# A change to a kernel

A Trainium2 kernel in raw Bass. Each change is traced through the code before it is run; then its result is given, and at the end why.

## The inputs

From the reference program:

~~~python
kernel_name = 'mk_gnn_preln_d1_gnn_r8_a946c1'
~~~

The reference program's inputs, by name, type and shape:

~~~text
x: float32 [12500, 256]
src: int32 [212500]
dst: int32 [212500]
L0_gnn_g0: float32 [256]
L0_gnn_b0: float32 [256]
L0_gnn_W1a: float32 [256, 256]
L0_gnn_b1a: float32 [256]
L0_gnn_g1: float32 [256]
L0_gnn_bt1: float32 [256]
L0_gnn_W1b: float32 [256, 256]
L0_gnn_b1b: float32 [256]
L0_gnn_W2a: float32 [256, 256]
L0_gnn_b2a: float32 [256]
L0_gnn_g2: float32 [256]
L0_gnn_bt2: float32 [256]
L0_gnn_W2b: float32 [256, 256]
L0_gnn_b2b: float32 [256]
~~~

## The kernel

This version passes the check below. Lines that stand in the diff are not repeated here, as marked.

~~~python
from contextlib import ExitStack
import concourse.bass as bass
from concourse import mybir
P = 128
N = 12500
D = 256
E = 212500
KC = D // P
LN_EPS = 1e-5
BN_EPS = 1e-5
NB = (N + P - 1) // P
NPAD = NB * P
# ... lines 13 to 18 stand in the diff
TAIL = E - (NG - 1) * GE
NS = NG + NB - 1
R = 4
RW = 272
NC_G = (NG + P - 1) // P
F32 = mybir.dt.float32
I32 = mybir.dt.int32
ALU = mybir.AluOpType
ACT = mybir.ActivationFunctionType
def build(nc, x, src, dst, g0, b0, W1a, b1a, g1, bt1, W1b, b1b, W2a, b2a, g2, bt2, W2b, b2b, out):
    tables = [nc.dram_tensor(f"node_rows_{i}", (NPAD, D), F32, kind="Internal").ap() for i in range(2)]
    layers = [(W1a, b1a, g1, bt1, W1b, b1b), (W2a, b2a, g2, bt2, W2b, b2b)]
    ctx = ExitStack()
    with ctx:
        def sb(name, shape, dt=F32):
            return ctx.enter_context(nc.sbuf_tensor(name, shape, dt))
        def pb(name, shape):
# ... lines 36 to 45 stand in the diff
        onehot = sb("onehot", [P, 2, G, P])
        iota_row = sb("iota_row", [P, P])
        part_col = sb("part_col", [P, 1])
        ident = sb("ident", [P, P])
        ones = sb("ones", [P, P])
        block_start = sb("block_start", [P, NB])
        block_starts_next = sb("block_starts_next", [P, NB - 1])
        walk_iota = sb("walk_iota", [P, NS])
        group_no = sb("group_no", [P, NC_G])
        group_dst_i = sb("group_dst_i", [P, NC_G], I32)
        group_dst = sb("group_dst", [P, NC_G])
        passed = sb("passed", [P, NB - 1])
        first_block = sb("first_block", [P, NC_G])
# ... lines 59 to 78 stand in the diff
        bn_shift = sb("bn_shift", [P, KC])
        bn_var = sb("bn_var", [P, KC])
        bn_root = sb("bn_root", [P, KC])
# ... lines 82 to 88 stand in the diff
        agg_ps = [pb(f"agg_ps{i}", [P, 512]) for i in range(2)]
# ... lines 90 to 96 stand in the diff
        setup_done = sem("setup_done")
        setup_products = sem("setup_products")
        walk_ready = sem("walk_ready")
        ln_step = sem("ln_step")
        waits_passed = sem("waits_passed")
        newton_step = sem("newton_step")
        ln_measured = sem("ln_measured")
        ln_scaled = sem("ln_scaled")
        ln_rooted = sem("ln_rooted")
        bn_rooted = sem("bn_rooted")
# ... lines 107 to 123 stand in the diff
        bn_step = sem("bn_step")
        bn_inverted = sem("bn_inverted")
        bn_fold = sem("bn_fold")
        act_ready = sem("act_ready")
        y_done = sem("y_done")
        y_biased = sem("y_biased")
        y_out = sem("y_out")
# ... lines 131 to 141 stand in the diff
            first = (NCH - 1) * CH * P
            cut = first + (CH - 1) * P
            return ((dram[first:cut, :].rearrange("(k p) f -> p k f", p=P), sbuf[:, 0:CH - 1, :]),
                    (dram[cut:N, :], sbuf[0:LAST, CH - 1, :]))
        def x_slot(i):
# ... lines 147 to 175 stand in the diff
                sp.dma_start(group_dst_i[0:n, c:c + 1], firsts.rearrange("(p j) -> p j", j=1),
                             allow_slow_non_contiguous=True).then_inc(edges_loaded, 16)
            for i, (wa, _, _, _, wb, bb) in enumerate(layers):
                sp.dma_start(w_a[i][:, :, :], wa.rearrange("(k p) f -> p k f", p=P)).then_inc(consts_loaded, 16)
                sp.dma_start(w_b[i][:, :, :], wb.rearrange("(k p) f -> p k f", p=P)).then_inc(consts_loaded, 16)
                sp.dma_start(bias_b[i][:, :], bb.partition_broadcast(P)).then_inc(consts_loaded, 16)
# ... lines 182 to 220 stand in the diff
            def load_again(c, i):
                sp.dma_start(x_slot(i), dram_chunk(x, c)).then_inc(x_again[i], 16)
            load_again(0, 0)
            load_again(1, 1)
            with sp.Fori(0, NCH // 2 - 2) as i:
                for j in range(2):
                    sp.wait_ge(y_out, i * (2 * CH) + (NB + (j + 1) * CH))
                    sp.dma_start(dram_chunk(out, i * 2 + j), chunk_of(i * 2 + j)).then_inc(out_stored, 16)
                    load_again(i * 2 + (j + 2), j)
            for c in range(NCH - 4, NCH):
                sp.wait_ge(y_out, NB + (c + 1) * CH)
                if c < NCH - 1:
                    sp.dma_start(dram_chunk(out, c), chunk_of(c)).then_inc(out_stored, 16)
                if c == NCH - 4:
                    load_again(NCH - 2, 0)
                if c == NCH - 3:
                    for dram, sbuf in short_chunk(x, x_slot(1)):
                        sp.dma_start(sbuf, dram).then_inc(x_again[1], 16)
            for dram, sbuf in short_chunk(out, chunk_of(NCH - 1)):
                sp.dma_start(dram, sbuf).then_inc(out_stored, 16)
# ... lines 241 to 249 stand in the diff
            pool.iota(block_start[:, :], [[P, NB]], base=0, channel_multiplier=0, allow_small_or_imprecise_dtypes=True)
            pool.iota(group_no[:, :], [[P, NC_G]], base=0, channel_multiplier=1, allow_small_or_imprecise_dtypes=True)
            pool.iota(walk_iota[:, :], [[1, NS]], base=0, channel_multiplier=0, allow_small_or_imprecise_dtypes=True)
            pool.memset(ones[:, :], 1.0)
            pool.memset(degree[:, :], 1.0)
# ... lines 255 to 276 stand in the diff
            mm.then_inc(setup_products, 1)
            pe.wait_ge(setup_done, 7 + 2 * NC_G)
            for c in range(NC_G):
                mm = pe.matmul(set_ps[0:1, c * P:(c + 1) * P], group_step[:, c:c + 1], ident[:, :],
                               start=(c == 0), stop=(c == NC_G - 1), skip_group_check=True)
            mm.then_inc(setup_products, 1)
            def transpose_block(n, par):
                pe.wait_ge(node_major_ready, n + 1)
                pe.wait_ge(transpose_read, n + 1)
                for k in range(KC):
                    mm = pe.transpose(tr_ps[par][:, k * P:(k + 1) * P], node_major[:, par, k * P:(k + 1) * P], ident[:, :])
                mm.then_inc(transposed, 1)
            with pe.Fori(0, NB // 2) as i:
                for j in range(2):
                    transpose_block(i * 2 + j, j)
            pe.wait_ge(bn_step, BN + 1)
            for v in range(2):
                for k in range(KC):
                    mm = pe.matmul(set_ps[:, (v * KC + k) * P:(v * KC + k + 1) * P], ones[:, :], diag[:, v, k, :],
                                   start=(v + k == 0), stop=(v + k == KC), skip_group_check=True)
# ... lines 297 to 305 stand in the diff
                    for t in range(G):
                        mm = pe.matmul(agg_ps[par][:, 0:width], onehot[:, par, t, :],
# ... lines 308 to 336 stand in the diff
                        m = i * 2 + (layer * NB + j)
                        pe.wait_ge(act_ready, m + 1)
                        pe.wait_ge(y_biased, m + 1)
                        for k in range(KC):
                            mm = pe.matmul(mm_ps[j][:, 0:D], feat_major[:, j, k, :], w_b[layer][:, k, :],
                                           start=(k == 0), stop=(k == KC - 1))
                        mm.then_inc(y_done, 1)
# ... lines 344 to 385 stand in the diff
                    copy_block(i * 2 + j, i * 2 + j, j)
            act.wait_ge(consts_loaded, 16 * CONST_DMAS)
# ... lines 388 to 423 stand in the diff
                        for k in range(KC):
# ... lines 425 to 437 stand in the diff
            dve.sem_inc(sums_added, 2)
            dve.sem_inc(transpose_read, 2)
            dve.sem_inc(y_biased, 2)
            def inverse_root(r, half, var, root, before, done):
                dve.reciprocal(r, root).then_inc(newton_step, 1)
                dve.wait_ge(newton_step, before + 1)
                dve.scalar_tensor_tensor(half, var, -0.5, r, ALU.mult, ALU.mult).then_inc(newton_step, 1)
                dve.wait_ge(newton_step, before + 2)
# ... lines 446 to 484 stand in the diff
            setup(dve.tensor_scalar(block_starts_next[:, :], block_start[:, 0:NB - 1], float(P), None, ALU.add))
            setup(dve.tensor_copy(group_dst[:, :], group_dst_i[:, :]))
            for c in range(NC_G):
                dve.wait_ge(setup_done, done)
                setup(dve.tensor_scalar(passed[:, :], block_starts_next[:, :], group_dst[:, c:c + 1], 0.0,
                                        ALU.is_le, ALU.add, accum_out=first_block[:, c:c + 1]))
            dve.wait_ge(setup_done, done)
            setup(dve.scalar_tensor_tensor(group_step[:, :], group_no[:, :], 0.0, first_block[:, :], ALU.is_gt, ALU.mult))
            dve.wait_ge(setup_done, done)
            setup(dve.tensor_tensor(group_step[:, :], group_step[:, :], group_no[:, :], ALU.add))
            dve.wait_ge(setup_done, done)
            for c in range(NC_G):
                setup(dve.tensor_scalar(reached[:, c, :], walk_iota[:, :], group_step[:, c:c + 1], None, ALU.is_ge))
            dve.wait_ge(setup_products, 1)
            setup(dve.tensor_scalar(step_group[:, :], set_ps[0:1, 0:NS], -1.0, None, ALU.add))
# ... lines 500 to 509 stand in the diff
                measure(lambda k: tr_ps[par][:, k * P:(k + 1) * P], b, width).then_inc(transpose_read, 1)
            with dve.Fori(0, NB // 2 - 1) as i:
                for j in range(2):
                    measure_h(i * 2 + j, j, P)
            measure_h(NB - 2, 0, P)
# ... lines 515 to 521 stand in the diff
                dve.tensor_scalar(bn_var[:, :], bn_mv[:, :, 1], BN_EPS, None, ALU.add).then_inc(bn_step, 1)
                dve.wait_ge(bn_rooted, which + 1)
                inverse_root(bn_rstd[:, :], bn_half[:, :], bn_var[:, :], bn_root[:, :], 3 * (NCH + which), bn_inverted)
                dve.wait_ge(bn_inverted, which + 1)
                dve.tensor_tensor(bn_scale[:, :], bn_rstd[:, :], gamma, ALU.mult).then_inc(bn_step, 1)
                dve.wait_ge(bn_step, base + 3)
                dve.scalar_tensor_tensor(bn_shift[:, :], bn_mv[:, :, 0], -1.0, bn_scale[:, :], ALU.mult, ALU.mult
                                         ).then_inc(bn_fold, 1)
                dve.wait_ge(bn_fold, which + 1)
                dve.tensor_tensor(bn_shift[:, :], bn_shift[:, :], beta, ALU.add).then_inc(bn_step, 1)
                dve.wait_ge(bn_step, base + 4)
            dve.wait_ge(consts_loaded, 16 * CONST_DMAS)
            dve.wait_ge(transpose_read, NB + 2)
            scale_and_shift(0, vec[:, 0, :], vec[:, 1, :])
            for v, column in enumerate((bn_scale, bn_shift)):
                for k in range(KC):
                    ins = dve.tensor_scalar(diag[:, v, k, :], ident[:, :], column[:, k:k + 1], None, ALU.mult)
            ins.then_inc(bn_step, 1)
            dve.wait_ge(setup_products, 3)
            dve.tensor_copy(affine_rows[:, :, :].rearrange("p v f -> p (v f)"), set_ps[:, :]).then_inc(setup_done, 1)
            done += 1
# ... lines 543 to 549 stand in the diff
                        block_start[:, bass.ds(b, 1)],
# ... lines 551 to 596 stand in the diff
                        par, b = u % 2, i * (2 * CH) + u
                        if layer == 1 and u == 0:
                            dve.wait_ge(x_again[0], i * 16 + 16)
                        if layer == 1 and u == CH:
                            dve.wait_ge(x_again[1], x_odd)
                        dve.wait_ge(y_done, b + (first + 3))
                        dve.tensor_tensor(pre_relu[:, par, :], mm_ps[par][:, 0:D], bias_b[layer][:, :], ALU.add
                                          ).then_inc(y_biased, 1)
                        dve.wait_ge(y_biased, b + (first + 3))
                        if layer == 0:
                            dve.tensor_scalar(block_of(b), pre_relu[:, par, :], 0.0, None, ALU.max).then_inc(y_out, 1)
                        else:
                            dve.scalar_tensor_tensor(block_of(b), pre_relu[:, par, :], 0.0, x_slot(u // CH)[:, u % CH, :],
                                                     ALU.max, ALU.add).then_inc(y_out, 1)
                with dve.Fori(0, NCH // 2 - 1) as i:
                    finish(i, i * 16 + 16)
                finish(NCH // 2 - 1, (NCH // 2 + 1) * 16)
            for layer in range(2):
                walk(layer)
                dense(layer)
_INS = ["x", "src", "dst"] + [f"L0_gnn_{n}" for n in
                              ("g0", "b0", "W1a", "b1a", "g1", "bt1", "W1b", "b1b", "W2a", "b2a", "g2", "bt2", "W2b", "b2b")]
def kernel(**inputs):
    import numpy as np
    import concourse.bacc as bacc
    from concourse.bass_utils import run_bass_kernel_spmd
    nc = bacc.Bacc("TRN2", target_bir_lowering=False, num_devices=1)
    arrays, aps = {}, []
    for name in _INS:
        a = np.ascontiguousarray(inputs[name])
        arrays[f"in_{name}"] = a
        aps.append(nc.dram_tensor(f"in_{name}", a.shape, mybir.dt.from_np(a.dtype), kind="ExternalInput").ap())
    out = nc.dram_tensor("out_0", (N, D), F32, kind="ExternalOutput").ap()
    build(nc, *aps, out)
    r = run_bass_kernel_spmd(nc, [arrays], core_ids=[0])
    return r.results[0]["out_0"]
~~~

## The check

Each version is built for the chip and then run in the instruction-level simulator with its race detector on. The run must end, and the outputs must be finite and agree with the reference within bounds. A version can fail by a data race, a semaphore race, a deadlock, NaN or inf, wrong values, a read of memory that it has not written, or a refusal by the build. The simulator fills memory that was never written with NaN and refuses most reads of bytes that still belong to an earlier tile.

## Change 1, to the kernel above

~~~diff
--- before.py
+++ after.py
@@ -13,6 +13,7 @@
 LAST = N - (NB - 1) * P
 CH = 7
 NCH = NB // CH
+LB = NCH // 2
 G = 8
 GE = G * P
 NG = (E + GE - 1) // GE
@@ -36,10 +37,9 @@
             return ctx.enter_context(nc.psum_tensor(name, shape, F32))
         def sem(name):
             return ctx.enter_context(nc.semaphore(name))
-        acc = sb("acc", [P, NB * D])
+        acc = sb("acc", [P, (NB + 1) * D])
         degree = sb("degree", [P, NB])
         rows = sb("rows", [P, R * G * RW])
-        src_all = sb("src_all", [P, NG * G], I32)
         dst_int = sb("dst_int", [P, NG * G], I32)
         dst_all = sb("dst_all", [P, NG * G])
         src_stage = sb("src_stage", [P, R * G], I32)
@@ -59,20 +59,22 @@
         group_step = sb("group_step", [P, NC_G])
         reached = sb("reached", [P, NC_G, NS])
         step_group = sb("step_group", [1, NS], I32)
+        step_block = sb("step_block", [1, NS], I32)
         step_slot = sb("step_slot", [1, NS], I32)
+        step_ends = sb("step_ends", [1, NS], I32)
         group_first_step = sb("group_first_step", [1, NC_G * P], I32)
         w_a = [sb(f"w_a{i}", [P, KC, D]) for i in range(2)]
         w_b = [sb(f"w_b{i}", [P, KC, D]) for i in range(2)]
         vec = sb("vec", [P, 8, KC])
         bias_b = [sb(f"bias_b{i}", [P, D]) for i in range(2)]
         ln_stats = sb("ln_stats", [P, CH, 6])
-        ln_mv = sb("ln_mv", [P, 2, CH, 2])
-        ln_var = sb("ln_var", [P, 2, CH])
-        ln_root = sb("ln_root", [P, 2, CH])
+        ln_mv = sb("ln_mv", [P, LB, CH, 2])
+        ln_var = sb("ln_var", [P, LB, CH])
+        ln_root = sb("ln_root", [P, LB, CH])
         ln_half = sb("ln_half", [P, CH])
-        ln_scale = sb("ln_scale", [P, 2, CH])
-        ln_bias = sb("ln_bias", [P, 2, CH])
-        bn_stats = sb("bn_stats", [P, KC, NB * 6])
+        ln_scale = sb("ln_scale", [P, LB, CH])
+        ln_bias = sb("ln_bias", [P, LB, CH])
+        bn_stats = sb("bn_stats", [P, KC, (NB + 1) * 6])
         bn_mv = sb("bn_mv", [P, KC, 2])
         bn_rstd = sb("bn_rstd", [P, KC])
         bn_scale = sb("bn_scale", [P, KC])
@@ -82,7 +84,7 @@
         bn_half = sb("bn_half", [P, KC])
         diag = sb("diag", [P, 2, KC, P])
         affine_rows = sb("affine_rows", [P, 2, D])
-        scaled = sb("scaled", [P, 2, D])
+        scaled = sb("scaled", [P, D])
         node_major = sb("node_major", [P, 2, D])
         feat_major = sb("feat_major", [P, 2, KC, P])
         pre_relu = sb("pre_relu", [P, 2, D])
@@ -90,7 +92,7 @@
         tr_ps = [pb(f"tr_ps{i}", [P, 512]) for i in range(2)]
         mm_ps = [pb(f"mm_ps{i}", [P, 512]) for i in range(2)]
         set_ps = pb("set_ps", [P, 512])
-        x_loaded = [sem(f"x_loaded{i}") for i in range(2)]
+        x_loaded = [sem(f"x_loaded{i}") for i in range(LB)]
         edges_loaded = sem("edges_loaded")
         consts_loaded = sem("consts_loaded")
         pool_consts = sem("pool_consts")
@@ -107,17 +109,19 @@
         ln_ready = sem("ln_ready")
         h_ready = sem("h_ready")
         table_stored = sem("table_stored")
-        src_staged = sem("src_staged")
+        src_staged = [sem(f"src_staged{i}") for i in range(R)]
         slot_landed = [sem(f"slot_landed{i}") for i in range(R)]
         groups_ready = sem("groups_ready")
-        groups_free = sem("groups_free")
         onehot_ready = sem("onehot_ready")
         steps_done = sem("steps_done")
         sums_added = sem("sums_added")
         node_major_ready = sem("node_major_ready")
         transposed = sem("transposed")
         transpose_read = sem("transpose_read")
-        scaled_ready = sem("scaled_ready")
+        sum_scaled = sem("sum_scaled")
+        sum_ready = sem("sum_ready")
+        sum_transposed = sem("sum_transposed")
+        sum_taken = sem("sum_taken")
         z_done = sem("z_done")
         z_kept = sem("z_kept")
         z_measured = sem("z_measured")
@@ -131,11 +135,11 @@
         x_again = [sem(f"x_again{i}") for i in range(2)]
         out_stored = sem("out_stored")
         def block_of(b):
-            return acc[:, bass.ds(b * D, D)]
+            return acc[:, bass.ds(b * D + D, D)]
         def half_block(b, k):
-            return acc[:, bass.ds(b * D + k * P, P)]
+            return acc[:, bass.ds(b * D + (D + k * P), P)]
         def chunk_of(c):
-            return acc[:, bass.ds(c * (CH * D), CH * D)].rearrange("p (k f) -> p k f", f=D)
+            return acc[:, bass.ds(c * (CH * D) + D, CH * D)].rearrange("p (k f) -> p k f", f=D)
         def dram_chunk(dram, c):
             return dram[bass.ds(c * (CH * P), CH * P), :].rearrange("(k p) f -> p k f", p=P)
         def short_chunk(dram, sbuf):
@@ -147,29 +151,31 @@
             return rows[:, i * CH * D:(i + 1) * CH * D].rearrange("p (k f) -> p k f", f=D)
         def at(table, i):
             return table[0:1, bass.ds(i, 1)]
-        EDGE_DMAS = 2 * (1 + (TAIL // G > 0) + (TAIL % G > 0)) + NC_G
+        TAIL_DMAS = (TAIL // G > 0) + (TAIL % G > 0)
+        EDGE_DMAS = 1 + TAIL_DMAS + NC_G
         CONST_DMAS = 6 + 8
-        PREP_COUNT = 4
         BN = 4
         block = ctx.enter_context(nc.Block())
         @block.sync
         def _(sp):
-            def load_x(c, i):
-                sp.dma_start(chunk_of(c), dram_chunk(x, c)).then_inc(x_loaded[i], 16)
-            load_x(0, 0)
-            load_x(1, 1)
+            for c in range(LB):
+                sp.dma_start(chunk_of(c), dram_chunk(x, c)).then_inc(x_loaded[c], 16)
             sp.wait_ge(pool_consts, 1)
             full, q, r = (NG - 1) * GE, TAIL // G, TAIL % G
-            for dram, table in ((src, src_all), (dst, dst_int)):
-                sp.dma_start(table[:, 0:(NG - 1) * G].rearrange("p (g j) -> p g j", j=G),
-                             dram[0:full].rearrange("(g p j) -> p g j", p=P, j=G)).then_inc(edges_loaded, 16)
-                last = table[:, (NG - 1) * G:NG * G]
+            def load_tail(dram, last, done):
                 if q:
-                    sp.dma_start(last[0:q, :], dram[full:full + q * G].rearrange("(p j) -> p j", j=G)
-                                 ).then_inc(edges_loaded, 16)
+                    sp.dma_start(last[0:q, :], dram[full:full + q * G].rearrange("(p j) -> p j", j=G)).then_inc(done, 16)
                 if r:
-                    sp.dma_start(last[q:q + 1, 0:r], dram[full + q * G:E].rearrange("(p j) -> p j", p=1)
-                                 ).then_inc(edges_loaded, 16)
+                    sp.dma_start(last[q:q + 1, 0:r], dram[full + q * G:E].rearrange("(p j) -> p j", p=1)).then_inc(done, 16)
+            for c in range(LB - 1):
+                sp.wait_ge(x_loaded[c], 16)
+                sp.dma_start(chunk_of(LB + c), dram_chunk(x, LB + c)).then_inc(x_loaded[c], 16)
+            sp.wait_ge(x_loaded[LB - 1], 16)
+            for dram, sbuf in short_chunk(x, chunk_of(NCH - 1)):
+                sp.dma_start(sbuf, dram).then_inc(x_loaded[LB - 1], 16)
+            sp.dma_start(dst_int[:, 0:(NG - 1) * G].rearrange("p (g j) -> p g j", j=G),
+                         dst[0:full].rearrange("(g p j) -> p g j", p=P, j=G)).then_inc(edges_loaded, 16)
+            load_tail(dst, dst_int[:, (NG - 1) * G:NG * G], edges_loaded)
             for c in range(NC_G):
                 n = min(P, NG - c * P)
                 firsts = dst[c * P * GE:c * P * GE + (n - 1) * GE + 1:GE]
@@ -182,39 +188,41 @@
             for i, v in enumerate((g0, b0, b1a, g1, bt1, b2a, g2, bt2)):
                 sp.dma_start(vec[:, i, :], v.rearrange("(k p) -> p k", p=P),
                              allow_slow_non_contiguous=True).then_inc(consts_loaded, 16)
+            def stage(g, slot):
+                sp.dma_start(src_stage[:, slot * G:(slot + 1) * G],
+                             src[bass.ds(g * GE, GE)].rearrange("(p j) -> p j", j=G)).then_inc(src_staged[slot], 16)
             def store_rows(t, c, done, count):
                 sp.wait_ge(done, count)
                 sp.dma_start(dram_chunk(tables[t], c), chunk_of(c)).then_inc(table_stored, 16)
-            with sp.Fori(0, NCH // 2 - 2) as i:
-                for j in range(2):
-                    store_rows(0, i * 2 + j, h_ready, i * 2 + (j + 1))
-                    load_x(i * 2 + (j + 2), j)
-            store_rows(0, NCH - 4, h_ready, NCH - 3)
-            load_x(NCH - 2, 0)
-            store_rows(0, NCH - 3, h_ready, NCH - 2)
-            sp.wait_ge(pool_consts, 2)
-            for dram, sbuf in short_chunk(x, chunk_of(NCH - 1)):
-                sp.dma_start(sbuf, dram).then_inc(x_loaded[1], 16)
-            store_rows(0, NCH - 2, h_ready, NCH - 1)
-            store_rows(0, NCH - 1, h_ready, NCH)
+            for slot in range(R):
+                stage(slot, slot)
+            with sp.Fori(0, NCH) as c:
+                store_rows(0, c, h_ready, c + 1)
             def ring(layer):
-                def group(i, j, free):
+                def group(i, j, refill):
                     sp.wait_ge(slot_landed[j], i * (16 * G) + (layer * (NG // R) + 1) * 16 * G)
                     sp.sem_inc(groups_ready, 1)
-                    if free:
+                    if refill:
                         first = sp.value_load(at(group_first_step, i * R + j), min_val=1, max_val=NS - 1)
                         sp.wait_ge(steps_done, first + layer * NS)
-                        sp.sem_inc(groups_free, 1)
+                        refill(i, j)
+                def usual(i, j):
+                    stage(i * R + (j - 1 + R), (j - 1) % R)
+                def tail(i, j):
+                    load_tail(src, src_stage[:, (R - 1) * G:R * G], src_staged[R - 1])
                 for j in range(R):
-                    group(0, j, j > 0)
-                with sp.Fori(1, NG // R) as i:
+                    group(0, j, usual if j else None)
+                with sp.Fori(1, NG // R - 1) as i:
                     for j in range(R):
-                        group(i, j, True)
-                sp.wait_ge(steps_done, (layer + 1) * NS)
-                sp.sem_inc(groups_free, 1)
+                        group(i, j, usual)
+                group(NG // R - 1, 0, tail)
+                for j in range(1, R):
+                    group(NG // R - 1, j, None)
             sp.wait_ge(walk_ready, 1)
-            sp.sem_inc(groups_free, R)
             ring(0)
+            sp.wait_ge(steps_done, NS)
+            for slot in range(R):
+                stage(slot, slot)
             with sp.Fori(0, NCH) as c:
                 store_rows(1, c, y_out, c * CH + CH)
             ring(1)
@@ -241,9 +249,9 @@
             sp.wait_ge(out_stored, 16 * (NCH + 1))
         @block.gpsimd
         def _(pool):
-            pool.memset(src_all[:, (NG - 1) * G:NG * G], 0)
             pool.memset(dst_int[:, (NG - 1) * G:NG * G], -1)
-            pool.memset(group_dst_i[:, :], NPAD).then_inc(pool_consts, 1)
+            pool.memset(group_dst_i[:, :], NPAD)
+            pool.memset(block_of(-1), 0.0)
             pool.memset(block_of(NB - 1), 0.0).then_inc(pool_consts, 1)
             pool.iota(iota_row[:, :], [[1, P]], base=0, channel_multiplier=0, allow_small_or_imprecise_dtypes=True)
             pool.iota(part_col[:, :], [[1, 1]], base=0, channel_multiplier=1, allow_small_or_imprecise_dtypes=True)
@@ -255,22 +263,26 @@
             pool.memset(rows[:, :].rearrange("p (t w) -> p t w", w=RW)[:, :, D:D + 1], 1.0).then_inc(pool_consts, 1)
             def gather(layer):
                 pool.wait_ge(table_stored, 16 * NCH * (layer + 1))
-                with pool.Fori(0, NG // R) as i:
+                def slot_of(slot, staged):
+                    pool.wait_ge(src_staged[slot], staged)
+                    pool.sem_inc(waits_passed, 1)
+                    for t in range(slot * G, (slot + 1) * G):
+                        pool.indirect_dma_start(
+                            rows[:, t * RW:t * RW + D], None, tables[layer][:, :],
+                            bass.IndirectOffsetOnAxis(src_stage[:, t:t + 1], 0)).then_inc(slot_landed[slot], 16)
+                before = [layer * (NG // R + (TAIL_DMAS - 1 if slot == R - 1 else 0)) * 16 for slot in range(R)]
+                with pool.Fori(0, NG // R - 1) as i:
                     for slot in range(R):
-                        pool.wait_ge(src_staged, i * R + (layer * NG + slot + 1))
-                        pool.sem_inc(waits_passed, 1)
-                        for t in range(slot * G, (slot + 1) * G):
-                            pool.indirect_dma_start(
-                                rows[:, t * RW:t * RW + D], None, tables[layer][:, :],
-                                bass.IndirectOffsetOnAxis(src_stage[:, t:t + 1], 0)).then_inc(slot_landed[slot], 16)
+                        slot_of(slot, i * 16 + (before[slot] + 16))
+                for slot in range(R):
+                    slot_of(slot, before[slot] + (NG // R - 1 + (TAIL_DMAS if slot == R - 1 else 1)) * 16)
             gather(0)
             gather(1)
         @block.tensor
         def _(pe):
             pe.sem_inc(transposed, 2)
-            pe.sem_inc(z_done, 2)
             pe.sem_inc(y_done, 2)
-            pe.wait_ge(pool_consts, 3)
+            pe.wait_ge(pool_consts, 2)
             pe.wait_ge(setup_done, 6 + 2 * NC_G)
             for c in range(NC_G):
                 mm = pe.matmul(set_ps[0:1, 0:NS], ones[:, 0:1], reached[:, c, :], start=(c == 0), stop=(c == NC_G - 1))
@@ -297,9 +309,9 @@
             mm.then_inc(setup_products, 1)
             def walk(layer):
                 width = D + 1 if layer == 0 else D
-                def step(s, par):
+                def step(s, par, after):
+                    slot = pe.value_load(at(step_slot, s), min_val=0, max_val=R - 1)
                     group = pe.value_load(at(step_group, s), min_val=0, max_val=NG - 1)
-                    slot = pe.value_load(at(step_slot, s), min_val=0, max_val=R - 1)
                     pe.wait_ge(sums_added, s + (layer * NS + 1))
                     pe.wait_ge(onehot_ready, s + (layer * NS + 1))
                     pe.wait_ge(groups_ready, group + (layer * NG + 1))
@@ -308,29 +320,27 @@
                                        rows[:, bass.ds(slot * (G * RW) + t * RW, width)],
                                        start=(t == 0), stop=(t == G - 1))
                     mm.then_inc(steps_done, 1)
+                    if after:
+                        ended = pe.value_load(at(step_ends, s - 1), min_val=0, max_val=1)
+                        with pe.If(ended == 1):
+                            first_product(pe.value_load(at(step_block, s), min_val=1, max_val=NB - 1))
+                def first_product(block_done):
+                    pe.wait_ge(sum_ready, block_done + layer * NB)
+                    for k in range(KC):
+                        mm = pe.transpose(tr_ps[0][:, k * P:(k + 1) * P], node_major[:, 0, k * P:(k + 1) * P], ident[:, :])
+                    mm.then_inc(sum_transposed, 1)
+                    pe.wait_ge(sum_taken, block_done + layer * NB)
+                    for o in range(KC):
+                        for k in range(KC):
+                            mm = pe.matmul(mm_ps[0][:, o * P:(o + 1) * P], w_a[layer][:, k, o * P:(o + 1) * P],
+                                           feat_major[:, 0, k, :], start=(o == 0 and k == 0),
+                                           stop=(o == KC - 1 and k == KC - 1), skip_group_check=True)
+                    mm.then_inc(z_done, 1)
+                step(0, 0, False)
                 with pe.Fori(0, NS // 2) as i:
                     for j in range(2):
-                        step(i * 2 + j, j)
-                step(NS - 1, (NS - 1) % 2)
-            def first_product(layer):
-                def multiply(m, par):
-                    pe.wait_ge(transpose_read, m + (NB + 3))
-                    pe.wait_ge(z_kept, m + 1)
-                    for o in range(KC):
-                        for k in range(KC):
-                            mm = pe.matmul(mm_ps[par][:, o * P:(o + 1) * P], w_a[layer][:, k, o * P:(o + 1) * P],
-                                           feat_major[:, par, k, :], start=(o == 0 and k == 0),
-                                           stop=(o == KC - 1 and k == KC - 1), skip_group_check=True)
-                    mm.then_inc(z_done, 1)
-                n = (layer + 1) * NB
-                transpose_block(n, 0)
-                with pe.Fori(0, NB // 2 - 1) as i:
-                    for j in range(2):
-                        transpose_block(i * 2 + (n + j + 1), 1 - j)
-                        multiply(i * 2 + (layer * NB + j), j)
-                transpose_block(n + NB - 1, 1)
-                multiply((layer + 1) * NB - 2, 0)
-                multiply((layer + 1) * NB - 1, 1)
+                        step(i * 2 + (j + 1), 1 - j, True)
+                first_product(NB)
             def second_product(layer):
                 with pe.Fori(0, NB // 2) as i:
                     for j in range(2):
@@ -344,42 +354,32 @@
             pe.wait_ge(consts_loaded, 16 * CONST_DMAS)
             for layer in range(2):
                 walk(layer)
-                first_product(layer)
                 second_product(layer)
         @block.scalar
         def _(act):
-            act.sem_inc(z_kept, 2)
-            def stage(layer, g, slot):
-                act.wait_ge(groups_free, g + (layer * NG + 1))
-                act.copy(src_stage[:, slot * G:(slot + 1) * G], src_all[:, bass.ds(g * G, G)]).then_inc(src_staged, 1)
+            act.sem_inc(z_kept, 1)
             def copy_block(b, n, par):
                 act.wait_ge(transposed, n + 1)
                 act.copy(node_major[:, par, :], block_of(b)).then_inc(node_major_ready, 1)
-            def ln_root_of(c, j):
-                act.wait_ge(ln_measured, c + 1)
-                act.activation(ln_root[:, j, :], ln_var[:, j, :], ACT.Sqrt).then_inc(ln_rooted, 1)
-            def normalize(i, j):
-                act.wait_ge(ln_ready, i * 2 + (j + 1))
-                for k in range(CH):
-                    b = i * (2 * CH) + (j * CH + k)
+            def ln_root_of(i, k):
+                act.wait_ge(ln_measured, i * LB + (k + 1))
+                act.activation(ln_root[:, k, :], ln_var[:, k, :], ACT.Sqrt).then_inc(ln_rooted, 1)
+            def normalize(i, k):
+                act.wait_ge(ln_ready, i * LB + (k + 1))
+                for u in range(CH):
+                    b = i * (LB * CH) + (k * CH + u)
                     ins = act.activation(block_of(b), block_of(b), ACT.Relu,
-                                         bias=ln_bias[:, j, k:k + 1], scale=ln_scale[:, j, k:k + 1])
+                                         bias=ln_bias[:, k, u:u + 1], scale=ln_scale[:, k, u:u + 1])
                 ins.then_inc(h_ready, 1)
-            ln_root_of(0, 0)
-            with act.Fori(0, NCH // 2 - 1) as i:
-                ln_root_of(i * 2 + 1, 1)
-                normalize(i, 0)
-                ln_root_of(i * 2 + 2, 0)
-                normalize(i, 1)
-            ln_root_of(NCH - 1, 1)
-            normalize(NCH // 2 - 1, 0)
-            normalize(NCH // 2 - 1, 1)
+            with act.Fori(0, 2) as i:
+                for k in range(LB):
+                    ln_root_of(i, k)
+                    if k:
+                        normalize(i, k - 1)
+                normalize(i, LB - 1)
             def bn_root_of(which):
                 act.wait_ge(bn_step, which * BN + (which > 0) + 2)
                 act.activation(bn_root[:, :], bn_var[:, :], ACT.Sqrt).then_inc(bn_rooted, 1)
-            act.wait_ge(edges_loaded, 16 * EDGE_DMAS)
-            for slot in range(R):
-                stage(0, slot, slot)
             act.wait_ge(h_ready, NCH)
             with act.Fori(0, NB // 2) as i:
                 for j in range(2):
@@ -388,36 +388,17 @@
             bn_root_of(0)
             def dense(layer):
                 bias_a = vec[:, 2 + 3 * layer, :]
-                def take(b, par):
-                    act.wait_ge(transposed, b + ((layer + 1) * NB + 3))
+                with act.Fori(0, NB) as b:
+                    act.wait_ge(sum_transposed, b + (layer * NB + 1))
+                    act.copy(feat_major[:, 0, :, :].rearrange("p k f -> p (k f)"), tr_ps[0][:, 0:D]).then_inc(sum_taken, 1)
                     act.wait_ge(z_done, b + (layer * NB + 1))
-                    act.copy(feat_major[:, par, :, :].rearrange("p k f -> p (k f)"), tr_ps[par][:, 0:D]
-                             ).then_inc(transpose_read, 1)
-                def keep(b, par):
-                    act.wait_ge(z_done, b + (layer * NB + 3))
                     for k in range(KC):
-                        ins = act.activation(half_block(b, k), mm_ps[par][:, k * P:(k + 1) * P], ACT.Identity,
+                        ins = act.activation(half_block(b, k), mm_ps[0][:, k * P:(k + 1) * P], ACT.Identity,
                                              bias=bias_a[:, k:k + 1])
                     ins.then_inc(z_kept, 1)
-                def ahead(b, par):
-                    if layer == 1:
-                        copy_block(b, b + 2 * NB, par)
-                if layer == 1:
-                    act.wait_ge(sums_added, 2 * NS + 2)
-                ahead(0, 0)
-                ahead(1, 1)
-                take(0, 0)
-                with act.Fori(0, NB // 2 - 1) as i:
-                    for j in range(2):
-                        ahead(i * 2 + (j + 2), j)
-                        take(i * 2 + (j + 1), 1 - j)
-                        keep(i * 2 + j, j)
-                take(NB - 1, 1)
-                keep(NB - 2, 0)
-                keep(NB - 1, 1)
                 bn_root_of(layer + 1)
                 act.wait_ge(bn_step, (2 + layer) * BN + 1)
-                act.wait_ge(z_kept, (layer + 1) * NB + 2)
+                act.wait_ge(z_kept, (layer + 1) * NB + 1)
                 with act.Fori(0, NB // 2) as i:
                     for j in range(2):
                         act.wait_ge(y_done, i * 2 + (layer * NB + j + 1))
@@ -425,13 +406,7 @@
                             ins = act.activation(feat_major[:, j, k, :], half_block(i * 2 + j, k), ACT.Relu,
                                                  bias=bn_shift[:, k:k + 1], scale=bn_scale[:, k:k + 1])
                         ins.then_inc(act_ready, 1)
-            with act.Fori(1, NG // R) as i:
-                for slot in range(R):
-                    stage(0, i * R + slot, slot)
             dense(0)
-            with act.Fori(0, NG // R) as i:
-                for slot in range(R):
-                    stage(1, i * R + slot, slot)
             dense(1)
         @block.vector
         def _(dve):
@@ -446,39 +421,37 @@
                 dve.tensor_tensor(half, half, r, ALU.mult).then_inc(newton_step, 1)
                 dve.wait_ge(newton_step, before + 3)
                 dve.scalar_tensor_tensor(r, half, 1.5, r, ALU.add, ALU.mult).then_inc(done, 1)
-            def ln_measure(i, j, c, loaded):
-                dve.wait_ge(x_loaded[j], loaded)
-                for k in range(CH):
-                    ins = dve.bn_stats(ln_stats[:, k, :], block_of(i * (2 * CH) + (j * CH + k)))
+            def ln_measure(i, k):
+                dve.wait_ge(x_loaded[k], i * (32 if k == LB - 1 else 16) + 16)
+                for u in range(CH):
+                    ins = dve.bn_stats(ln_stats[:, u, :], block_of(i * (LB * CH) + (k * CH + u)))
                 ins.then_inc(ln_step, 1)
-                dve.wait_ge(ln_step, c * 2 + 1)
+                dve.wait_ge(ln_step, i * (2 * LB) + (2 * k + 1))
                 dve.sem_inc(waits_passed, 1)
-                for k in range(CH):
-                    ins = dve.bn_aggr(ln_mv[:, j, k, :], ln_stats[:, k, :])
+                for u in range(CH):
+                    ins = dve.bn_aggr(ln_mv[:, k, u, :], ln_stats[:, u, :])
                 ins.then_inc(ln_step, 1)
-                dve.wait_ge(ln_step, c * 2 + 2)
-                dve.tensor_scalar(ln_var[:, j, :], ln_mv[:, j, :, 1], LN_EPS, None, ALU.add).then_inc(ln_measured, 1)
-            def ln_finish(j, c):
-                dve.wait_ge(ln_rooted, c + 1)
-                inverse_root(ln_scale[:, j, :], ln_half[:, :], ln_var[:, j, :], ln_root[:, j, :], c * 3, ln_scaled)
-                dve.wait_ge(ln_scaled, c + 1)
-                dve.scalar_tensor_tensor(ln_bias[:, j, :], ln_mv[:, j, :, 0], -1.0, ln_scale[:, j, :], ALU.mult, ALU.mult
+                dve.wait_ge(ln_step, i * (2 * LB) + (2 * k + 2))
+                dve.tensor_scalar(ln_var[:, k, :], ln_mv[:, k, :, 1], LN_EPS, None, ALU.add).then_inc(ln_measured, 1)
+            def ln_finish(i, k):
+                dve.wait_ge(ln_rooted, i * LB + (k + 1))
+                inverse_root(ln_scale[:, k, :], ln_half[:, :], ln_var[:, k, :], ln_root[:, k, :],
+                             i * (3 * LB) + 3 * k, ln_scaled)
+                dve.wait_ge(ln_scaled, i * LB + (k + 1))
+                dve.scalar_tensor_tensor(ln_bias[:, k, :], ln_mv[:, k, :, 0], -1.0, ln_scale[:, k, :], ALU.mult, ALU.mult
                                          ).then_inc(ln_ready, 1)
-            ln_measure(0, 0, 0, 16)
-            with dve.Fori(0, NCH // 2 - 1) as i:
-                ln_measure(i, 1, i * 2 + 1, i * 16 + 16)
-                ln_finish(0, i * 2)
-                ln_measure(i + 1, 0, i * 2 + 2, i * 16 + 32)
-                ln_finish(1, i * 2 + 1)
-            ln_measure(NCH // 2 - 1, 1, NCH - 1, (NCH // 2 + 1) * 16)
-            ln_finish(0, NCH - 2)
-            ln_finish(1, NCH - 1)
+            with dve.Fori(0, 2) as i:
+                for k in range(LB):
+                    ln_measure(i, k)
+                    if k:
+                        ln_finish(i, k - 1)
+                ln_finish(i, LB - 1)
             done = 0
             def setup(ins):
                 nonlocal done
                 ins.then_inc(setup_done, 1)
                 done += 1
-            dve.wait_ge(pool_consts, 3)
+            dve.wait_ge(pool_consts, 2)
             dve.wait_ge(edges_loaded, 16 * EDGE_DMAS)
             setup(dve.tensor_scalar(ident[:, :], iota_row[:, :], part_col[:, 0:1], None, ALU.is_equal))
             setup(dve.tensor_copy(dst_all[:, :], dst_int[:, :]))
@@ -500,10 +473,15 @@
             dve.wait_ge(setup_products, 2)
             dve.tensor_copy(group_first_step[:, :], set_ps[0:1, 0:NC_G * P])
             dve.wait_ge(setup_done, done)
+            setup(dve.tensor_tensor(step_ends[:, 0:NS - 1], step_group[:, 0:NS - 1], step_group[:, 1:NS], ALU.subtract))
+            dve.memset(step_ends[:, NS - 1:NS], 1)
+            dve.tensor_tensor(step_block[:, :], walk_iota[0:1, :], step_group[:, :], ALU.subtract)
+            dve.wait_ge(setup_done, done)
+            dve.tensor_scalar(step_ends[:, 0:NS - 1], step_ends[:, 0:NS - 1], 1.0, None, ALU.add)
             dve.tensor_scalar(step_slot[:, :], step_group[:, :], R - 1, None, ALU.bitwise_and).then_inc(walk_ready, 1)
             def measure(half, b, width):
                 for k in range(KC):
-                    ins = dve.bn_stats(bn_stats[:, k, bass.ds(b * 6, 6)], half(k)[:, 0:width])
+                    ins = dve.bn_stats(bn_stats[:, k, bass.ds(b * 6 + 6, 6)], half(k)[:, 0:width])
                 return ins
             def measure_h(b, par, width):
                 dve.wait_ge(transposed, b + 3)
@@ -515,7 +493,7 @@
             measure_h(NB - 1, 1, LAST)
             def scale_and_shift(which, gamma, beta):
                 for k in range(KC):
-                    ins = dve.bn_aggr(bn_mv[:, k, :], bn_stats[:, k, :])
+                    ins = dve.bn_aggr(bn_mv[:, k, :], bn_stats[:, k, 6:(NB + 1) * 6])
                 ins.then_inc(bn_step, 1)
                 base = which * BN + (which > 0)
                 dve.wait_ge(bn_step, base + 1)
@@ -543,7 +521,7 @@
             def walk(layer):
                 def place(s, par):
                     group = dve.value_load(at(step_group, s), min_val=0, max_val=NG - 1)
-                    b = nc.s_assert_within(s - group, 0, NB - 1, skip_runtime_bounds_check_because="the walk ends at the last block")
+                    b = dve.value_load(at(step_block, s), min_val=0, max_val=NB - 1)
                     dve.scalar_tensor_tensor(
                         onehot[:, par, :, :],
                         dst_all[:, bass.ds(group * G, G)].unsqueeze(2).to_broadcast([P, G, P]),
@@ -551,46 +529,38 @@
                         iota_row[:, :].unsqueeze(1).to_broadcast([P, G, P]),
                         ALU.subtract, ALU.is_equal).then_inc(onehot_ready, 1)
                 def add(s, par):
-                    group = dve.value_load(at(step_group, s), min_val=0, max_val=NG - 1)
-                    b = nc.s_assert_within(s - group, 0, NB - 1, skip_runtime_bounds_check_because="the walk ends at the last block")
+                    b = dve.value_load(at(step_block, s), min_val=0, max_val=NB - 1)
                     dve.wait_ge(steps_done, s + (layer * NS + 1))
                     dve.wait_ge(sums_added, s + (layer * NS + 2))
                     if layer == 0:
                         dve.tensor_tensor(degree[:, bass.ds(b, 1)], degree[:, bass.ds(b, 1)],
                                           agg_ps[par][:, D:D + 1], ALU.add)
                     dve.tensor_tensor(block_of(b), block_of(b), agg_ps[par][:, 0:D], ALU.add).then_inc(sums_added, 1)
+                    ended = dve.value_load(at(step_ends, s), min_val=0, max_val=1)
+                    with dve.If(ended == 1):
+                        dve.wait_ge(z_kept, b + (layer * NB + 1))
+                        measure(lambda k: half_block(b - 1, k), b - 1, P)
+                        dve.wait_ge(sums_added, s + (layer * NS + 3))
+                        if layer == 0:
+                            dve.tensor_tensor(scaled[:, :], block_of(b), affine_rows[:, 0, :], ALU.mult).then_inc(sum_scaled, 1)
+                            dve.wait_ge(sum_scaled, b + 1)
+                            dve.scalar_tensor_tensor(node_major[:, 0, :], affine_rows[:, 1, :], degree[:, bass.ds(b, 1)],
+                                                     scaled[:, :], ALU.mult, ALU.add).then_inc(sum_ready, 1)
+                        else:
+                            dve.tensor_scalar(node_major[:, 0, :], block_of(b), 1.0, None, ALU.mult).then_inc(sum_ready, 1)
+                if layer == 0:
+                    dve.wait_ge(setup_done, done)
                 place(0, 0)
                 with dve.Fori(0, NS // 2) as i:
                     for j in range(2):
                         place(i * 2 + (j + 1), 1 - j)
                         add(i * 2 + j, j)
                 add(NS - 1, (NS - 1) % 2)
+                dve.wait_ge(z_kept, (layer + 1) * NB + 1)
+                measure(lambda k: half_block(NB - 1, k), NB - 1, LAST).then_inc(z_measured, 1)
             def dense(layer):
                 first = layer * NB
-                def affine(b, par):
-                    dve.tensor_tensor(scaled[:, par, :], block_of(b), affine_rows[:, 0, :], ALU.mult
-                                      ).then_inc(scaled_ready, 1)
-                    dve.wait_ge(transposed, b + (NB + 1))
-                    dve.wait_ge(scaled_ready, b + 1)
-                    dve.scalar_tensor_tensor(node_major[:, par, :], affine_rows[:, 1, :], degree[:, bass.ds(b, 1)],
-                                             scaled[:, par, :], ALU.mult, ALU.add).then_inc(node_major_ready, 1)
-                def measure_z(b, width):
-                    dve.wait_ge(z_kept, b + (first + 3))
-                    measure(lambda k: half_block(b, k), b, width).then_inc(z_measured, 1)
-                dve.wait_ge(sums_added, (layer + 1) * NS + 2)
-                if layer == 0:
-                    dve.wait_ge(setup_done, done)
-                    affine(0, 0)
-                with dve.Fori(0, NB // 2 - 1) as i:
-                    for j in range(2):
-                        if layer == 0:
-                            affine(i * 2 + (j + 1), 1 - j)
-                        measure_z(i * 2 + j, P)
-                if layer == 0:
-                    affine(NB - 1, 1)
-                measure_z(NB - 2, P)
-                measure_z(NB - 1, LAST)
-                dve.wait_ge(z_measured, first + NB)
+                dve.wait_ge(z_measured, layer + 1)
                 scale_and_shift(layer + 1, vec[:, 3 + 3 * layer, :], vec[:, 4 + 3 * layer, :])
                 def finish(i, x_odd):
                     for u in range(2 * CH):
~~~

### Trace

1. Hunks in order.
   - `LB = NCH // 2`. Constants: NB=98, LAST=84, NCH=14, LB=7, NG=208, TAIL=532, NS=305, NC_G=2, NG//R=52.
   - `acc` gains a leading block, and `src_all` goes.
   - `step_block` and `step_ends` are added; the LN buffers get LB slots, `bn_stats` gets a leading slot, and `scaled` is single.
   - Semaphores: `x_loaded` has 7, `src_staged` has R; `groups_free` and `scaled_ready` go; `sum_scaled`, `sum_ready`, `sum_transposed` and `sum_taken` come in.
   - `block_of`, `half_block` and `chunk_of` shift by D.
   - SP: x loads, tail load, staging from DRAM, new `ring`.
   - Pool: memsets, and `gather` waits per slot.
   - PE: `step` with `If`, and `first_product` on tr_ps[0]/mm_ps[0].
   - ACT: LN loop, single-buffer `dense`.
   - DVE: LN loop, step tables, measuring inside the walk.

2. Space. `src_all` frees 208*8*4 = 6656 bytes per partition and `scaled` frees 1024. `acc` adds 1024, the two step tables add 2440, and the LN slots and `bn_stats` add about 1.2 KiB. The total falls.

3. x loads. `x_loaded[c]` reaches 16, SP waits for it, then loads chunk 7+c. For c=6 two tail DMAs take it to 48. DVE waits `i*(32 if k == LB - 1 else 16) + 16`: 16 then 32, and 16 then 48 for k=6. Each wait is a full count. The tail of block 97 lands on a memset, ordered by `sp.wait_ge(pool_consts, 1)`. The two remaining `pool_consts` increments match the new waits of 2.

4. LN loop. `ln_step` rises by 2 per chunk, and the waits `i*14 + 2k+1` and `+2` match. `newton_step` starts at `i*21 + 3k`, which is three times the chunk index; BN then starts at 42. Could `ln_scale[:, 0]` be overwritten at i=1 while ACT reads it for i=0? DVE waits for `ln_rooted` 8, which ACT increments after normalize(0,6). ACT is strict FIFO by the Trainium skill's PSUM page, so the reads precede the write.

5. Step tables. `step_ends[s] = step_group[s] - step_group[s+1] + 1` is 0 when the group advances and 1 when the block advances. The last entry is 1, giving 97+1 = 98 ends. `step_block = s - step_group` ends at 304-207 = 97. The add to `step_ends` waits on `setup_done`. Readers: PE has waited for `bn_step` BN+1, and DVE waits on `setup_done` at the start of the layer-0 walk; both increments come later on the DVE queue than the writes. Operands all start at partition 0. PE's 6+2*NC_G and 7+2*NC_G counts precede the new `setup` call.

6. Walk handshake, layer 0, block b ending at step s.
   - DVE adds, waits `z_kept >= b + 1` (seeded with 1, so block b-1 is kept), and measures block b-1. For b=0 this is the zeroed lead block into `bn_stats` slot 0, and `bn_aggr` starts at column 6.
   - DVE waits `sums_added >= s + 3`, its own add, writes node_major[0] and increments `sum_ready`.
   - PE, after step s+1, waits `sum_ready >= b+1`, transposes, waits `sum_taken`, multiplies, and increments `z_done`.
   - ACT takes, then keeps.

   Is there a cycle? Step s+1 needs adds only through s-1 and the onehot placed before add(s). Should block b+1 end at s+1, DVE waits for z of block b, and PE reaches that product straight after step s+1. No cycle. The final pair is `first_product(NB)` against the last `add`, and then `z_kept` reaches 99.

7. Reuse of single buffers. mm_ps[0] is rewritten after `sum_taken` for the next block, and ACT issues that copy after the previous keep. tr_ps[0] is rewritten after `sum_taken`. feat_major[0] is rewritten by ACT after `z_done`. node_major[0] is rewritten after `z_kept`, which implies the transpose finished. No bank is shared at once. In the layer tail `act_ready` follows the last keep, so the second product's write of mm_ps[0] is ordered.

8. Staging counts. SP issues groups 0–3. Group (0,1) stages group 4 into slot 0, after `steps_done` reaches the first step of group 1. At i=25, j=2, group 105 goes into slot 1. At i=50, j=3, group 206 goes into slot 2. At (51,0) the tail, group 207, goes into slot 3 with two DMAs. Slots 0–2 get 52*16 and slot 3 gets 53*16; Pool waits 52*16 and 53*16, and `before` carries the same numbers into layer 1. Unwritten tail entries keep group 203's valid indices, and `dst_int` is -1 there, so the one-hot is zero.

9. Removed waits in `ring`. The old ring ended with `sp.wait_ge(steps_done, (layer + 1) * NS)`. The new ring ends with `group(NG // R - 1, j, None)` for j=1..3, where only `slot_landed[j]` is waited for. After `ring(0)` the line `sp.wait_ge(steps_done, NS)` stands, so layer 0 is covered. After `ring(1)` no such line stands. What does SP do next? The next lines are `def load_again` followed by `load_again(0, 0)` and `load_again(1, 1)`.

10. `load_again` writes `x_slot(i)` = `rows[:, i*CH*D:(i+1)*CH*D]`: elements 0–1791 for i=0 and 1792–3583 for i=1. A ring slot is G*RW = 2176 elements, so x_slot(0) lies in slot 0 and x_slot(1) covers the end of slot 0 and part of slot 1. In layer 1 those slots last hold groups 204 and 205, which PE reads in its `matmul` from `rows[:, bass.ds(slot * (G * RW) + t * RW, width)]`.

11. Is there another order? SP's last wait on `steps_done` is at (51,0): first step of group 204, plus NS. It covers steps before group 204 only. The later wait for `slot_landed[3]` of group 207 follows Pool, which followed the tail staging, which followed that same `steps_done` value. `slot_landed[1]` and `[2]` say only that gathers arrived. None of them carries the completion of group 204's or 205's steps. The first `y_out` wait comes after both `load_again` calls. The Trainium skill's DMA page states that any semaphore wait happens on the issuing sequencer before dispatch, and here that sequencer has no such wait.

12. So x DMAs into `rows` are unordered against PE reads of groups 204 and 205 in layer 1. Even if the gather of 207 usually outlasts group 204, that is timing and not order. PE may also be held back by DVE's block ends, which SP does not watch.

13. Forecast. The walk handshake, counts and buffers close, and the build shows no refused operand. The one fault is the lost final `steps_done` wait before `load_again` reuses `rows`. It is present on every schedule as an unordered write against reads, so the race detector should report a data race late in layer 1. Wrong values or a hang would rank behind it.

Verdict before the run: it fails with a data race (chance of passing: 5 in 100).

### Result

The version failed with a data race.

~~~text
RaceCondition: Single-core race (core 0)
WRITE(rows) without proper synchronization with prior op READ(rows) which is PE instruction #6405, but this WRITE is only synchronized with PE instructions through #6398. The current op is SDMA packets on HWDGE queue of SP (qSPDynamicHW) engines 0,1,2,3,4,5,6,7,8,9,10,11,12,13,14,15 (#480 on engine 0).
Prior Instruction I-1703 :  PE Matmult out=[dt.float32@agg_ps0_set:[[512, 128], [1, 256]]] in=[dt.float32@rows_set:R[PE_tmp_1701][[8704, 128], [1, 256]], dt.float32@onehot_set:[[2048, 128], [1, 128]]] start_tensor_calc=True stop_tensor_calc=False tile_size=(128, 128) tile_position=(0, 0) 
Current Instruction I-512 :  SP DMACopy out=[dt.float32@rows_set:[[8704, 128], [256, 7], [1, 256]]] in=[dt.float32@in_x_set:[[256, 128], [32768, 7], [1, 256]]] queue=qSPDynamicHW mode=Copy oob_is_err=True cce_op=AluOpType.bypass single_packet=False ant_dge_precooked=True  update:S[x_again0]+=16
~~~

## Trying a fix

Steps 9 to 12 found it: I-512, the `x_again0` write from `load_again(0, 0)`, reaches `rows` ordered only through PE #6398, while #6405 may still be reading. `load_again(1, 1)` shares the gap. SP needs the layer-1 steps through group 205 finished; one wait after `ring(1)` covers both.

~~~diff
--- before.py
+++ after.py
@@ -227,4 +227,5 @@
                 store_rows(1, c, y_out, c * CH + CH)
             ring(1)
+            sp.wait_ge(steps_done, 2 * NS)
             def load_again(c, i):
                 sp.dma_start(x_slot(i), dram_chunk(x, c)).then_inc(x_again[i], 16)
~~~

PE raises `steps_done` once per step, so 2 * NS = 610 is its final total and puts every walk read of `rows` before both loads. No deadlock follows: SP has already released every group, and the walk does not need `x_again`. The risk left is a fault in the layer-1 tail that the early stop hid; its handshakes there are mostly those of the passing kernel. Chance of passing: 91 in 100.

The patched version passed the check.

The run confirms that the wait closes the reported race and that the layer-1 tail behind it passes; the patched version was not run on a chip. It cures the fault. It gives up the overlap of the first two `load_again` DMAs with the last steps, those of groups 206 and 207 included, whose slots they do not touch. The wait could equally stand at the end of `ring`, with the count `(layer + 1) * NS`. The `load_again(1, 1)` half was not tested alone.

## Why change 1 failed

The deciding rule, that a DMA over a buffer must be ordered after the completion of the reads of what it overwrites, comes from the message and the code. Before the change, the closing `sp.wait_ge(steps_done, (layer + 1) * NS)` of `ring` stood in both layers, and in layer 1 it held back both `load_again` calls. On a chip nothing else orders the DMA after the matmul, since the Trainium skill's DMA page leaves ordering to the issuing sequencer's semaphore wait. PE could multiply x data; not run.

The trace in hindsight. The forecast was right, and steps 9 to 11 decided it.

Step 2 is false at "the LN slots and `bn_stats` add about 1.2 KiB": `ln_mv` adds 280 bytes per partition, the four other widened LN buffers 140 each and `bn_stats` 48, which is 888 bytes. Its conclusion, that the total falls, stands.

Step 11's "The first `y_out` wait comes after both `load_again` calls" holds for layer 1's outputs only: `store_rows(1, c, y_out, c * CH + CH)` waits on `y_out` before `ring(1)`, for layer 0's.

The failing run did not name the group 205 pair of step 12. The code leaves it unordered in the same way, and the patched version orders both pairs with one wait.

To carry over. When a ring's closing wait is removed or moved out of a shared per-layer function, check after each call what next overwrites the ring's memory, and whether the waits that remain order that write after the final readers have finished rather than only after the steps before them.
